# A change to a kernel

A Trainium2 kernel in raw Bass. Each change is traced through the code before it is run; then its result is given, and at the end why.

## The inputs

From the reference program:

~~~python
kernel_name = 'mk_macaron_d1_jaxref_r4_5ff95c'
~~~

The reference program's inputs, by name, type and shape:

~~~text
L0_attn_x: float32 [4, 2048, 256]
L0_attn_W_q: float32 [256, 256]
L0_attn_W_k: float32 [256, 256]
L0_attn_W_v: float32 [256, 256]
L0_attn_W_g: float32 [256, 256]
L0_attn_W_o: float32 [256, 256]
L0_attn_log_decay: float32 [256]
L0_ffn_norm_g: float32 [256]
L0_ffn_norm_b: float32 [256]
L0_ffn_slot_g: float32 [256]
L0_ffn_slot_b: float32 [256]
L0_ffn_scale: float32 [1]
L0_ffn_slot_embeds: float32 [16, 64, 256]
L0_ffn_Wg: float32 [16, 256, 512]
L0_ffn_bg: float32 [16, 512]
L0_ffn_Wu: float32 [16, 256, 512]
L0_ffn_bu: float32 [16, 512]
L0_ffn_Wd: float32 [16, 512, 256]
L0_ffn_bd: float32 [16, 256]
~~~

## The kernel

This version passes the check below. Parts that the changes do not touch are left out, as marked.

~~~python
import math
from collections import namedtuple
from contextlib import ExitStack
import concourse.bass as bass
from concourse import mybir
F32 = mybir.dt.float32
F32R = mybir.dt.float32r
ALU = mybir.AluOpType
ACT = mybir.ActivationFunctionType
AX_X = mybir.AxisListType.X
P = 128
B, T, D = 4, 2048, 256
E, S, F = 16, 64, 512
CHUNK = 32
EPS = 1e-5
KD = D // P
# ... lines 17 to 19 left out
GT = 4
GN = GT * P
NG = T // GN
BANK = 512
# ... lines 24 to 26 left out
AT_ROW_MAX = AT_SLOTS + 4 * KD * SL * B
AT_LOGITS = AT_ROW_MAX + 4 * B * NG * GT
# ... lines 29 to 31 left out
LOGITS_GROUP = 4 * NSC * GN
# ... lines 33 to 40 left out
    def sem(self, name):
        self.named[name] = self.nc.alloc_semaphore(self.tag + name)
        self.sems.append(self.named[name])
        return self.named[name]
# ... lines 45 to 48 left out
class Stage:
    def __init__(self, al, tag):
        self.al, self.tag, self.named = al, tag, {}
    def sb(self, name, shape, offset, dt=F32):
        return self.al.nc.alloc_sbuf_tensor_at(self.al.tag + self.tag + name, shape, dt, offset=offset)
    def row(self, offset, *tensors):
        made = []
        for name, shape, dt in tensors:
            made.append(self.sb(name, shape, offset, dt))
            offset += -(-4 * math.prod(shape[1:]) // 32) * 32
        return made
    def sem(self, name):
        self.named[name] = self.al.sem(self.tag + name)
        return self.named[name]
# ... lines 63 to 69 left out
def pool_wait(pool, c, sem, value, col=0):
    pool.wait_ge(sem, value)
    pool.tensor_tensor(c["pool_carrier"][:, col:col + 1], c["minus_half"][:, 0:1], c["minus_half"][:, 0:1], ALU.add)
def token_places(al, tag):
    st = Stage(al, tag)
    place = AT_EXP + 4 * NSC * GN
    xin = st.row(place, *((f"xin{i}", [P, GT, D], F32) for i in range(2)))
    xT_hi = st.row(place + 12288, *((f"xT_hi{i}", [P, KD, GN], F32R) for i in range(2)))
    xT_lo = st.row(place + 20480, *((f"xT_lo{i}", [P, KD, GN], F32R) for i in range(2)))
    stats0, stats1, mv0, mv1, var_eps0, var_eps1, rstd0, rstd1 = st.row(
        AT_SMALL, ("stats0", [P, GT, 6], F32), ("stats1", [P, GT, 6], F32), ("mv0", [P, GT, 2], F32), ("mv1", [P, GT, 2], F32),
        ("var_eps0", [P, GT], F32), ("var_eps1", [P, GT], F32), ("rstd0", [P, GT], F32), ("rstd1", [P, GT], F32))
    return Tokens(xin, xT_hi, xT_lo, (stats0, stats1), (mv0, mv1), (var_eps0, var_eps1), (rstd0, rstd1))
def first_tokens(al, c, tag, tk, x_in, banks):
# ... lines 84 to 92 left out
    def statistics(dve):
        dve.wait_ge(loaded[0], DMA)
        for t in range(GT):
            dve.bn_stats(tk.stats[0][:, t, :], tk.xin[0][:, t, :]).then_inc(stats_done, 1)
        dve_wait(dve, c, stats_done, GT)
        for t in range(GT):
            dve.bn_aggr(tk.mv[0][:, t, :], tk.stats[0][:, t, :]).then_inc(mv_done, 1)
    def scale(pool):
        pool_wait(pool, c, mv_done, GT)
        pool.tensor_scalar(tk.var_eps[0][:, :], tk.mv[0][:, :, 1], 1.0 + EPS, EPS * EPS, ALU.mult, ALU.add).then_inc(var_done, 1)
        pool.wait_ge(var_done, 1)
        pool.tensor_tensor(tk.rstd[0][:, :], tk.var_eps[0][:, :], c["minus_half"][:, 0:GT], ALU.pow).then_inc(rstd_done, 1)
    def normalize(dve):
        dve.wait_ge(rstd_done, 1)
        dve.wait_ge(mv_done, GT)
        for t in range(GT):
            dve.tensor_scalar(tk.xin[0][:, t, :], tk.xin[0][:, t, :], tk.mv[0][:, t, 0:1], tk.rstd[0][:, t:t + 1],
                              ALU.subtract, ALU.mult).then_inc(xn_done, 1)
    def transpose(pe):
        pe.wait_ge(xn_done, GT)
        for k in range(KD):
            for t in range(GT):
                mm = pe.transpose(banks[k][:, t * P:(t + 1) * P], tk.xin[0][:, t, k * P:(k + 1) * P], c["ident"][:, :])
            mm.then_inc(tr_done, 1)
    def hi(act):
        for k in range(KD):
            act.wait_ge(tr_done, k + 1)
            act.activation(tk.xT_hi[0][:, k, :], banks[k][:, :], ACT.Copy).then_inc(hi_done, 1)
    def lo(dve, k):
        dve.wait_ge(hi_done, k + 1)
        dve.tensor_tensor(tk.xT_lo[0][:, k, :], banks[k][:, :], rd(tk.xT_hi[0][:, k, :]), ALU.subtract).then_inc(lo_done, 1)
    return FirstTokens(load, all_loaded, statistics, scale, normalize, transpose, hi, lo)
def setup_stage(nc, c, prm, mask_dram, tk):
    with ExitStack() as ctx:
        al = Scope(nc, ctx, "su_")
# ... lines 128 to 133 left out
        stats, mv = al.sb("stats", [P, NSC, 6]), al.sb("mv", [P, NSC, 2])
        var_eps, rstd = al.sb("var_eps", [P, NSC]), al.sb("rstd", [P, NSC])
        banks = [al.ps(f"bank{i}", [P, BANK]) for i in range(8)]
        tr, tokens_tr, small = banks[0:KD * HB], banks[KD * HB:KD * HB + KD], banks[KD * HB + KD]
        ps_shift = banks[KD * HB + KD + 1]
# ... lines 139 to 149 left out
        tokens = first_tokens(al, c, "next_", tk, prm["x"], tokens_tr)
# ... lines 151 to 157 left out
        def _(sp):
# ... lines 159 to 162 left out
            tokens.load(sp, 0)
# ... lines 164 to 170 left out
            tokens.load(sp, 1)
            sp.wait_ge(mask_done, 2)
            sp.dma_start(mask_dram, mask[:, :]).then_inc(mask_stored, DMA)
            tokens.all_loaded(sp)
# ... lines 175 to 177 left out
        def _(pool):
# ... lines 179 to 186 left out
            pool.tensor_scalar(var_eps[:, :], mv[:, :, 1], 1.0, EPS, ALU.mult, ALU.add).then_inc(var_done, 1)
            pool.wait_ge(var_done, 1)
            pool.wait_ge(const_done, 3)
            pool.tensor_tensor(rstd[:, :], var_eps[:, :], c["minus_half"][:, 0:NSC], ALU.pow).then_inc(rstd_done, 1)
            tokens.scale(pool)
# ... lines 192 to 206 left out
        def _(dve):
# ... lines 208 to 217 left out
            for t in range(NSC):
                if t % PER == 0:
                    dve.wait_ge(emb_loaded[t // PER], DMA)
                dve.bn_stats(stats[:, t, :], emb[:, t, :]).then_inc(stats_done, 1)
            for t in range(NSC):
                dve.wait_ge(stats_done, t + 1)
                dve.bn_aggr(mv[:, t, :], stats[:, t, :]).then_inc(mv_done, 1)
# ... lines 225 to 231 left out
            tokens.statistics(dve)
# ... lines 233 to 238 left out
            for t in range(NSC):
                dve.tensor_scalar(emb[:, t, :], emb[:, t, :], mv[:, t, 0:1], rstd[:, t:t + 1],
                                  ALU.subtract, ALU.mult).then_inc(emb_done, 1)
            tokens.normalize(dve)
# ... lines 243 to 247 left out
            for k in range(KD):
                tokens.lo(dve, k)
# ... lines 250 to 255 left out
        def _(pe):
# ... lines 257 to 263 left out
            tokens.transpose(pe)
# ... lines 265 to 278 left out
        def _(act):
# ... lines 280 to 285 left out
            for n in range(KD * HB):
                k, half = half_of(n)
                act.wait_ge(tr_done, n + 1)
                act.activation(plain[:, k, half], tr[n][:, :], ACT.Copy).then_inc(plain_done, 1)
            for n in range(KD * HB):
                k, half = half_of(n)
                act.wait_ge(weights_done, n + 1)
                act.activation(c["emb_hi"][:, k, half], weights[:, k, half], ACT.Copy).then_inc(hi_done, 1)
            tokens.hi(act)
            act.wait_ge(bias_tr, 1)
            act.activation(c["biases"][:, :], small[:, 0:2 * E * KF], ACT.Copy).then_inc(bias_done, 1)
def route_stage(c, al, tk, banks, experts, x_in, x_stored, slots, neg_row_max, logits_dram, xn_dram, inv_dram):
    lt = al.sb("lt", [P, NG, NSC, GN], AT_LOGITS)
    et = al.sb("et", [P, NSC, GN], AT_EXP)
    place = AT_EXP + 4 * NSC * GN
    xin, xT_hi, xT_lo, stats, mv, var_eps, rstd = tk
    over_chunks = al.sb("over_chunks", [P, 2, GN], place + 8192)
    xback = al.row(AT_PARTS, *((f"xback{i}", [P, GT, D], F32) for i in range(2)))
    xs_hi = al.row(AT_PARTS + 8192, *((f"xs_hi{i}", [P, D], F32R) for i in range(2)))
    xs_lo = al.row(AT_PARTS + 10240, *((f"xs_lo{i}", [P, D], F32R) for i in range(2)))
    e_hi = al.row(AT_PARTS + 12288, *((f"e_hi{i}", [P, SL], F32R) for i in range(2)))
    e_lo = al.row(AT_PARTS + 20480, *((f"e_lo{i}", [P, SL], F32R) for i in range(2)))
    inv_rows = al.sb("inv_rows", [P, SL], AT_PARTS + 28672)
    gmax, gsum, neg_max, tsum, inv, minus_mean0, minus_mean1, offset0, offset1 = al.row(
# ... lines 310 to 312 left out
    minus_mean, offset = (minus_mean0, minus_mean1), (offset0, offset1)
    xT = al.sb("xT", [P, KD, GN], AT_SMALL + 2048)
    ps_l, ps_t, ps_s = banks[0:2], banks[2:4], banks[4:8]
# ... lines 316 to 344 left out
    def exists(b, g, ahead):
        return not isinstance(b, int) or b * NG + g + ahead <= LAST
    def row_bank(b, g):
        if isinstance(b, int) and b == 0 and g < NG - 2:
            return ps_s[g]
        return ps_t[0] if exists(b, g, 2) else ps_l[(g + 1) % 2]
    def group_behind(b, g, lag):
        return (b, g - lag) if g >= lag else (b - 1, g - lag + NG)
    def pool_makes_lo(b, g):
        return (isinstance(b, int) and b == 0) or g in (0, NG - 1)
# ... lines 355 to 358 left out
    def wait_normalized(eng, i, b, g):
        if isinstance(b, int) and b == 0 and g < 2:
# ... lines 361 to 363 left out
    def wait_lo(eng, b, g):
        if isinstance(b, int) and b == 0:
# ... lines 366 to 424 left out
    def pool_program(pool):
        def norm_scale(i, par):
            pool_wait(pool, c, mv_done, GT * (i + 1))
            pool.tensor_scalar(var_eps[par][:, :], mv[par][:, :, 1], 1.0 + EPS, EPS * EPS,
                               ALU.mult, ALU.add).then_inc(var_done, 1)
            pool.wait_ge(var_done, i + 1)
            pool.tensor_tensor(rstd[par][:, :], var_eps[par][:, :], c["minus_half"][:, 0:GT],
                               ALU.pow).then_inc(rstd_done, 1)
        def norm_offset(i, par, count):
            pool.tensor_scalar(minus_mean[par][:, :], mv[par][:, :, 0], -1.0, 0.0, ALU.mult, ALU.add).then_inc(minus_done, 1)
            pool.wait_ge(rstd_done, i + 1)
            pool.wait_ge(minus_done, count)
            pool.tensor_tensor(offset[par][:, :], minus_mean[par][:, :], rstd[par][:, :], ALU.mult).then_inc(offset_done, 1)
# ... lines 438 to 450 left out
        def transposed_lo(i, par):
            for k in range(KD):
                pool.wait_ge(xT_hi_done, KD * i + k + 1)
                pool.tensor_tensor(xT_lo[par][:, k, :], xT[:, k, :], rd(xT_hi[par][:, k, :]),
# ... lines 455 to 458 left out
        def emit(b, fill, drain):
            first = isinstance(b, int) and b == 0
# ... lines 461 to 489 left out
    def dve_program(dve):
        for s, count in ((lo_by_dve, KD), (stats_done, GT), (mv_done, GT), (xn_done, 1), (tsum_done, 1), (e_lo_done, 1), (scaled, 3)):
            dve.sem_inc(s, count)
        def token_stats(i, par):
            if not (isinstance(i, int) and i < 2):
                dve.wait_ge(x_loaded[par], DMA * (i // 2))
            for t in range(GT):
                dve.bn_stats(stats[par][:, t, :], xin[par][:, t, :]).then_inc(stats_done, 1)
            dve_wait(dve, c, stats_done, GT * (i + 1))
            for t in range(GT):
                dve.bn_aggr(mv[par][:, t, :], stats[par][:, t, :]).then_inc(mv_done, 1)
        def transposed_lo(i, par, k):
            dve.wait_ge(xT_hi_done, KD * i + k + 1)
            dve.tensor_tensor(xT_lo[par][:, k, :], ps_t[k][:, :], rd(xT_hi[par][:, k, :]),
# ... lines 504 to 532 left out
        def exp_lo(j, t, h):
            n = HB * (GT * j + t) + h
            dve.wait_ge(e_hi_done, n + 1)
            dve.tensor_tensor(e_lo[t % 2][:, h * BANK:(h + 1) * BANK], ps_t[h][:, :],
                              rd(e_hi[t % 2][:, h * BANK:(h + 1) * BANK]), ALU.subtract).then_inc(e_lo_done, 1)
        def normalize(i):
            dve.wait_ge(rstd_done, i + 1)
            dve.wait_ge(mv_done, GT * (i + 1))
            for t in range(GT):
                last = dve.tensor_scalar(xin[i][:, t, :], xin[i][:, t, :], mv[i][:, t, 0:1],
                                         rstd[i][:, t:t + 1], ALU.subtract, ALU.mult)
# ... lines 544 to 646 left out
    def act_program(act):
        def transposed_hi(i, par, k, keep):
            act.wait_ge(xT_tr, KD * i + k + 1)
            if keep:
                act.activation(xT[:, k, :], ps_t[k][:, :], ACT.Copy)
            act.activation(xT_hi[par][:, k, :], ps_t[k][:, :], ACT.Copy).then_inc(xT_hi_done, 1)
        def normalize(b, g, par, tiles=range(GT)):
            if exists(b, g, 2) and act_normalizes(b, g):
                for t in tiles:
                    if t == 0:
                        act.wait_ge(offset_done, by_act(b, g))
                    last = act.activation(xin[par][:, t, :], xin[par][:, t, :], ACT.Identity, bias=offset[par][:, t:t + 1],
                                          scale=rstd[par][:, t:t + 1])
# ... lines 660 to 673 left out
        def emit(b, fill, drain):
            for g in range(NG):
# ... lines 676 to 733 left out
                if drain:
                    for t in range(GT):
                        act.wait_ge(dispatched, 1 + GT * j + t)
                        for h in range(HB):
                            act.wait_ge(e_tr, 1 + HB * (GT * j + t) + h + 1)
                            act.activation(e_hi[t % 2][:, h * BANK:(h + 1) * BANK], ps_t[h][:, :],
                                           ACT.Copy).then_inc(e_hi_done, 1)
# ... lines 741 to 769 left out
    def pe_program(pe):
        def transpose_tokens(i, par, b, g):
            wait_normalized(pe, i, b, g)
            for k in range(KD):
                for t in range(GT):
                    mm = pe.transpose(ps_t[k][:, t * P:(t + 1) * P], xin[par][:, t, k * P:(k + 1) * P],
                                      c["ident"][:, :])
                mm.then_inc(xT_tr, 1)
        def logits(b, g, i, par, sc, start_of_phase):
# ... lines 779 to 783 left out
            for k in range(KD):
                pe.matmul(ps_l[sc % 2][:, :], c["emb_hi"][:, k, cols], xT_hi[par][:, k, :], start=k == 0, stop=False)
                pe.matmul(ps_l[sc % 2][:, :], c["emb_hi"][:, k, cols], xT_lo[par][:, k, :], start=False, stop=False)
                mm = pe.matmul(ps_l[sc % 2][:, :], c["emb_lo"][:, k, cols], xT_hi[par][:, k, :],
# ... lines 788 to 794 left out
        def transpose_exp(j, g, t, fill, halves=range(HB)):
            for h in halves:
                for n in range(BANK // P):
                    mm = pe.transpose(ps_t[h][:, n * P:(n + 1) * P],
# ... lines 799 to 820 left out
        def emit(b, fill, drain):
            for g in range(NG):
                i = b * NG + g
                j = i - NG
                begin = isinstance(b, int) and b == 0 and g == 0
# ... lines 826 to 915 left out
def expert_stage(nc, c, al, banks, route, combine, prm, slots, eout, neg_row_max, max_rows_dram):
    R = B * S
    GU, DN = [P, KD, F], [P, KF, D]
    raw0 = al.row(AT_EXP, ("raw_g0", GU, F32), ("raw_u0", GU, F32), ("raw_d0", DN, F32))
    raw1 = al.row(AT_EXP + 12288, ("raw_g1", GU, F32), ("raw_u1", GU, F32), ("raw_d1", DN, F32))
    gu0 = al.row(AT_EXP + 24576, ("hi_g0", GU, F32R), ("hi_u0", GU, F32R), ("lo_g0", GU, F32R), ("lo_u0", GU, F32R))
    gu1 = al.row(AT_LOGITS + 3 * LOGITS_GROUP, ("hi_g1", GU, F32R), ("hi_u1", GU, F32R), ("lo_g1", GU, F32R), ("lo_u1", GU, F32R))
    dn = al.row(AT_LOGITS + 2 * LOGITS_GROUP, ("hi_d0", DN, F32R), ("lo_d0", DN, F32R), ("hi_d1", DN, F32R), ("lo_d1", DN, F32R))
    raw = {n: (raw0[i], raw1[i]) for i, n in enumerate("gud")}
    hi = {"g": (gu0[0], gu1[0]), "u": (gu0[1], gu1[1]), "d": (dn[0], dn[2])}
    lo = {"g": (gu0[2], gu1[2]), "u": (gu0[3], gu1[3]), "d": (dn[1], dn[3])}
    in_hi0, in_lo0 = al.row(AT_EXP + 40960, ("in_hi0", [P, KD, R], F32R), ("in_lo0", [P, KD, R], F32R))
    in_hi1, in_lo1 = al.row(AT_PARTS, ("in_hi1", [P, KD, R], F32R), ("in_lo1", [P, KD, R], F32R))
    in_hi, in_lo = (in_hi0, in_hi1), (in_lo0, in_lo1)
    gel = al.row(AT_PARTS + 4096, *((f"gel{q}", [P, KF, R], F32) for q in range(2)))
    h_hi = al.row(AT_PARTS + 12288, *((f"h_hi{q}", [P, KF, R], F32R) for q in range(2)))
    h_lo = al.row(AT_PARTS + 20480, *((f"h_lo{q}", [P, KF, R], F32R) for q in range(2)))
    bd = al.row(AT_PARTS + 28672, *((f"bd{q}", [P, D], F32) for q in range(2)))
    max_parts, max_rows = al.row(AT_PARTS + 30720, ("max_parts", [P, 2, B * NG * GT], F32R), ("max_rows", [P, P], F32))
    ps_h, ps_o, ps_m = banks[0:4], banks[4:6], banks[6]
    max_hi_done, max_lo_done, max_tr, max_out, max_stored = (
        al.sem(n) for n in ("max_hi_done", "max_lo_done", "max_tr", "max_out", "max_stored"))
# ... lines 938 to 955 left out
    def down_parts(pool, q, e):
        pool.tensor_scalar(hi["d"][q][:, :, :], raw["d"][q][:, :, :], 1.0, 0.0, ALU.mult, ALU.add).then_inc(down_hi, 1)
        pool.wait_ge(down_hi, e + 1)
        pool.tensor_tensor(lo["d"][q][:, :, :], raw["d"][q][:, :, :], rd(hi["d"][q][:, :, :]),
# ... lines 960 to 967 left out
    def first_gate_lo(dve):
        dve.wait_ge(first_hi, 1)
        dve.tensor_tensor(lo["g"][0][:, :, :], raw["g"][0][:, :, :], rd(hi["g"][0][:, :, :]), ALU.subtract).then_inc(gate_lo, 1)
    def first_up_lo(pool):
        pool.wait_ge(first_hi, 2)
        pool.tensor_tensor(lo["u"][0][:, :, :], raw["u"][0][:, :, :], rd(hi["u"][0][:, :, :]), ALU.subtract).then_inc(up_lo, 1)
# ... lines 974 to 976 left out
    def slots_hi(act, e, q):
        act.activation(in_hi[q][:, :, :].rearrange("p k (b s) -> p k b s", s=S), slots[:, :, e, :, :],
                       ACT.Copy).then_inc(in_hi_done, 1)
# ... lines 980 to 985 left out
    def second_gate_up(act):
        act.wait_ge(gate_up_loaded[1], 2 * DMA)
        for n in "gu":
            act.activation(hi[n][1][:, :, :], raw[n][1][:, :, :], ACT.Copy).then_inc(gate_up_hi, 1)
    def gate_parts_lo(dve, e, q):
        dve.wait_ge(gate_up_hi, 2 * e - 1)
        dve.tensor_tensor(lo["g"][q][:, :, :], raw["g"][q][:, :, :], rd(hi["g"][q][:, :, :]), ALU.subtract).then_inc(gate_lo, 1)
# ... lines 993 to 1000 left out
    def sp_program(sp):
# ... lines 1002 to 1006 left out
        def emit(pair, first):
            for q in range(2):
# ... lines 1009 to 1013 left out
                load_bias(e - 2, q, isinstance(pair, int) and pair == 1)
# ... lines 1015 to 1025 left out
    def pool_program(pool):
        def emit(pair, first):
            for q in range(1 if first else 0, 2):
# ... lines 1029 to 1032 left out
                pool.tensor_tensor(lo["u"][q][:, :, :], raw["u"][q][:, :, :], rd(hi["u"][q][:, :, :]),
# ... lines 1034 to 1040 left out
    def act_program(act):
        def weights_hi(e, pair, q):
            act.wait_ge(gate_up_loaded[q], 2 * DMA * (pair + 1))
            act.wait_ge(hidden_mm, KF * (e - 1))
            for n in "gu":
                act.activation(hi[n][q][:, :, :], raw[n][q][:, :, :], ACT.Copy).then_inc(gate_up_hi, 1)
            slots_hi(act, e, q)
        act.wait_ge(route["last_slots_done"], KD * HB)
        def emit(pair, first, last):
            for q in range(2):
# ... lines 1051 to 1062 left out
                act.activation(h_hi[q][:, :, :], gel[q][:, :, :], ACT.Copy).then_inc(h_hi_done, 1)
        slots_hi(act, 1, 1)
        act.wait_ge(route["row_max_done"], B * NG)
        act.activation(max_parts[:, 0, :], neg_row_max[:, :, :, :].rearrange("p b g t -> p (b g t)"), ACT.Copy).then_inc(max_hi_done, 1)
        emit(0, True, False)
        act.wait_ge(max_tr, 1)
        act.activation(max_rows[:, :], ps_m[:, 0:P], ACT.Copy).then_inc(max_out, 1)
# ... lines 1070 to 1114 left out
    def pe_program(pe):
        def hidden(e, q, first):
# ... lines 1117 to 1119 left out
            for f in range(KF):
# ... lines 1121 to 1123 left out
                for i, n in enumerate("gu"):
                    out = ps_h[f][:, i * R:(i + 1) * R]
                    for k in range(KD):
                        pe.matmul(out, hi[n][q][:, k, cols], in_hi[q][:, k, :], start=k == 0, stop=False)
                        pe.matmul(out, hi[n][q][:, k, cols], in_lo[q][:, k, :], start=False, stop=False)
                        mm = pe.matmul(out, lo[n][q][:, k, cols], in_hi[q][:, k, :], start=False, stop=k == KD - 1)
                mm.then_inc(hidden_mm, 1)
        def down(e, q, first):
# ... lines 1132 to 1135 left out
            for r in range(R // P):
                out, rows = ps_o[q][:, r * D:(r + 1) * D], slice(r * P, (r + 1) * P)
                for f in range(KF):
                    pe.matmul(out, h_hi[q][:, f, rows], hi["d"][q][:, f, :], start=f == 0, stop=False)
                    pe.matmul(out, h_hi[q][:, f, rows], lo["d"][q][:, f, :], start=False, stop=False)
                    mm = pe.matmul(out, h_lo[q][:, f, rows], hi["d"][q][:, f, :], start=False, stop=f == KF - 1)
# ... lines 1142 to 1162 left out
def combine_stage(nc, c, al, banks, experts, x_in, x_out, logits_dram, max_rows_dram, eout, stored, following):
# ... lines 1164 to 1175 left out
    lt = [al.sb("lt0", [P, NSC, GN], first_place), al.sb("lt1", [P, NSC, GN], AT_LOGITS + 3 * LOGITS_GROUP)]
    e_hi = al.sb("e_hi", [P, NSC, GN], AT_EXP, F32R)
    e_lo = al.sb("e_lo", [P, NSC, GN], AT_EXP + 24576, F32R)
    xin0, xin1, xout0, xout1 = al.row(AT_LOGITS + 2 * LOGITS_GROUP, *((n, [P, GT, D], F32) for n in ("xin0", "xin1", "xout0", "xout1")))
    xin, xout = (xin0, xin1), (xout0, xout1)
    eo = al.sb("eo", [P, 2, NSC, W], AT_SLOTS, F32R)
    max_rows = [al.sb("max_rows0", [P, GN], first_place + 16384, F32R), al.sb("max_rows1", [P, GN], AT_EXP + 16384, F32R)]
    ones = al.sb("ones", [P, P], first_place + 18432, F32R)
    half_inv = [al.sb(f"half_inv{t}", [P, 1], first_place + 18944 + 32 * t) for t in range(GT)]
    ps_y, ps_e, ps_r = banks[0:4], (banks[7], banks[4]), (banks[6], banks[5])
# ... lines 1186 to 1191 left out
    att = following(banks[5:7]) if following else None
# ... lines 1193 to 1204 left out
    def exists(b, g, ahead):
        return not isinstance(b, int) or b * NG + g + ahead <= LAST
    def known(b, g):
        return b * NG + g if isinstance(b, int) else B * NG
    def ahead_of(b):
        return att is not None and isinstance(b, int) and b == B - 1
# ... lines 1211 to 1228 left out
        for sc in range(begin, end):
# ... lines 1230 to 1239 left out
    def sp_program(sp):
# ... lines 1241 to 1247 left out
        for done in (experts["gate_lo"], experts["up_lo"], experts["down_lo"]):
            sp.wait_ge(done, E)
# ... lines 1250 to 1302 left out
        for sc in range(NSC - 1):
# ... lines 1304 to 1318 left out
    def dve_program(dve):
# ... lines 1320 to 1333 left out
        for sc in range(NSC):
# ... lines 1335 to 1338 left out
        def emit(b):
            for g in range(NG):
                i = b * NG + g
                n = known(b, g)
                for sc in range(NSC):
# ... lines 1344 to 1354 left out
                    if ahead_of(b):
                        if (g, sc) in ((1, 4), (1, 6), (2, 1), (2, 3)):
                            att.statistics(dve, 2 * g - 2 + (sc in (3, 6)))
# ... lines 1358 to 1361 left out
    def act_program(act):
        def slot_out_hi(b, par, sc):
            act.activation(eo[:, par, sc, 0:D], eout[:, b, sc, :], ACT.Copy).then_inc(eo_hi_done, 1)
# ... lines 1365 to 1375 left out
        def hi_part(n, par, sc, first):
# ... lines 1377 to 1383 left out
            act.activation(e_hi[:, sc, :], src, ACT.Copy).then_inc(hi_done, 1)
        act.wait_ge(experts["in_lo_done"], E)
        for done in (experts["gate_lo"], experts["up_lo"], experts["down_lo"]):
            act.wait_ge(done, E)
# ... lines 1388 to 1460 left out
                    for sc in range(TAIL, NSC):
                        if t == 0:
                            lo_ready(i, sc)
                        mm = by_lo(i, bpar, t, sc)
                    mm.then_inc(mixed, 1)
                    if ahead_of(b) and g == NG - 1 and t < KD:
                        att.transpose(pe, t)
        batches(pe, emit)
    return FirstGroup(load_first, make_ones, first_shifts, first_spread), \
        (sp_program, pool_program, dve_program, act_program, pe_program)
def attention_places(al, tag):
    st = Stage(al, tag)
    after_outputs = AT_SLOTS + 2 * 4 * GT * D
    free = AT_EXP + 40960
    xout = st.row(AT_SLOTS, *((f"xout{i}", [P, GT, D], F32) for i in range(2)))
    base0, base1, xT_hi1, xT_lo1, xT1, qT, v, gate0, sc = st.row(
        after_outputs, ("base0", [P, GT, D], F32), ("base1", [P, GT, D], F32), ("xT_hi1", [P, KD, GN], F32R),
        ("xT_lo1", [P, KD, GN], F32R), ("xT1", [P, KD, GN], F32), ("qT", [P, KD, GN], F32), ("v", [P, GT, D], F32),
        ("gate0", [P, KD, GN], F32), ("sc", [P, GT, P], F32))
    raw = st.row(AT_LOGITS, *((f"raw_{n}", [P, KD, D], F32) for n in "qkvgo"))
# ... lines 1481 to 1486 stand in the diff
        free + 16384, ("mask", [P, P], F32), ("xin0", [P, GT, D], F32), ("xn0", [P, GT, D], F32), ("xT0", [P, KD, GN], F32), ("xT_hi0", [P, KD, GN], F32R),
        ("stats", [P, GT, 6], F32), ("mv0", [P, GT, 2], F32), ("mv1", [P, GT, 2], F32), ("var_eps", [P, GT], F32),
# ... lines 1489 to 1495 stand in the diff
    x_loaded = [al.sem(f"n_x_loaded{i}") for i in range(2)]
    names = ("w_tr", "w_hi_done", "w_lo_done", "stats_done", "mv_done",
             "var_done", "rstd_done", "minus_done", "offset_done", "xn_done", "xT_tr", "xT_out", "xT_hi_done", "xT_lo_done")
    (w_tr, w_hi_done, w_lo_done, stats_done, mv_done,
     var_done, rstd_done, minus_done, offset_done, xn_done, xT_tr, xT_out, xT_hi_done, xT_lo_done) = (al.sem("n_" + n) for n in names)
    jobs = [(n, k) for n in "mvgo" for k in range(KD)]
    raw = pl.raw
    def load_tokens(sp, i):
        sp.wait_ge(x_stored[i], DMA)
        sp.dma_start(pl.xin[i][:, :, :], x_g[i]).then_inc(x_loaded[i], DMA)
        if i == 0:
            sp.dma_start(pl.mask[:, :], mask_dram).then_inc(mask_loaded, DMA)
    def load_weights(sp, names):
        for n in names:
            sp.dma_start(raw[n][:, :, :], prm["W_" + n].rearrange("(k p) d -> p k d", p=P)).then_inc(w_loaded, DMA)
    def all_loaded(sp):
        sp.wait_ge(x_loaded[1], DMA)
        sp.wait_ge(mask_loaded, DMA)
    def statistics(dve, t):
        if t == 0:
            dve.wait_ge(x_loaded[0], DMA)
        dve.bn_stats(pl.stats[:, t, :], pl.xin[0][:, t, :]).then_inc(stats_done, 1)
        if t == GT - 1:
            dve_wait(dve, c, stats_done, GT)
            for t in range(GT):
                dve.bn_aggr(pl.mv[0][:, t, :], pl.stats[:, t, :]).then_inc(mv_done, 1)
    def scale(pool):
        pool_wait(pool, c, mv_done, GT)
        pool.tensor_scalar(pl.var_eps[:, :], pl.mv[0][:, :, 1], 1.0, EPS, ALU.mult, ALU.add).then_inc(var_done, 1)
        pool.wait_ge(var_done, 1)
        pool.tensor_tensor(pl.rstd[0][:, :], pl.var_eps[:, :], c["minus_half"][:, 0:GT], ALU.pow).then_inc(rstd_done, 1)
        pool.tensor_scalar(pl.minus_mean[:, :], pl.mv[0][:, :, 0], -1.0, 0.0, ALU.mult, ALU.add).then_inc(minus_done, 1)
        pool.wait_ge(rstd_done, 1)
        pool.wait_ge(minus_done, 1)
        pool.tensor_tensor(pl.offset[:, :], pl.minus_mean[:, :], pl.rstd[0][:, :], ALU.mult).then_inc(offset_done, 1)
    def normalize(act, t):
        if t == 0:
            act.wait_ge(offset_done, 1)
        act.activation(pl.xn[0][:, t, :], pl.xin[0][:, t, :], ACT.Identity, bias=pl.offset[:, t:t + 1],
                       scale=pl.rstd[0][:, t:t + 1]).then_inc(xn_done, 1)
    def weights(pe, n):
# ... lines 1537 to 1540 left out
        for m in range(2):
            w, k = jobs[2 * n + m]
            cols = slice(k * P, (k + 1) * P)
            for j in range(KD):
                if w == "m":
                    mm = pe.matmul(banks[n % 2][:, m * D:(m + 1) * D], raw["q"][:, j, cols], raw["k"][:, j, :],
                                   start=j == 0, stop=j == KD - 1)
                else:
                    mm = pe.transpose(banks[n % 2][:, m * D + j * P:m * D + (j + 1) * P], raw[w][:, j, cols], c["ident"][:, :])
        mm.then_inc(w_tr, 1)
    def weights_hi(act, n):
        act.wait_ge(w_tr, n + 1)
        for m in range(2):
            w, k = jobs[2 * n + m]
            act.activation(pl.w_hi[w][:, k, :], banks[n % 2][:, m * D:(m + 1) * D], ACT.Copy).then_inc(w_hi_done, 1)
    def weights_lo(dve, n):
        dve.wait_ge(w_hi_done, 2 * (n + 1))
        for m in range(2):
            w, k = jobs[2 * n + m]
            dve.tensor_tensor(pl.w_lo[w][:, k, :], banks[n % 2][:, m * D:(m + 1) * D], rd(pl.w_hi[w][:, k, :]),
                              ALU.subtract).then_inc(w_lo_done, 1)
    def transpose(pe, k):
        pe.wait_ge(xn_done, GT)
        pe.wait_ge(w_lo_done, 6 + 2 * k)
        for t in range(GT):
            mm = pe.transpose(banks[k][:, t * P:(t + 1) * P], pl.xn[0][:, t, k * P:(k + 1) * P], c["ident"][:, :])
        mm.then_inc(xT_tr, 1)
    def tokens_hi(act, k):
        act.wait_ge(xT_tr, k + 1)
        act.activation(pl.xT[0][:, k, :], banks[k][:, :], ACT.Copy).then_inc(xT_out, 1)
        act.wait_ge(xT_out, k + 1)
        act.activation(pl.xT_hi[0][:, k, :], pl.xT[0][:, k, :], ACT.Copy).then_inc(xT_hi_done, 1)
    def tokens_lo(dve, k):
        dve.wait_ge(xT_hi_done, k + 1)
        dve.tensor_tensor(pl.xT_lo[0][:, k, :], pl.xT[0][:, k, :], rd(pl.xT_hi[0][:, k, :]), ALU.subtract).then_inc(xT_lo_done, 1)
    return AttentionAhead(load_tokens, load_weights, all_loaded, statistics, scale,
                          normalize, weights, weights_hi, weights_lo, transpose, tokens_hi, tokens_lo)
def attention_stage(nc, c, tag, pl, x_in, x_stored, x_out, stored, tk):
    NGR = B * NG
    with ExitStack() as ctx:
        al = Scope(nc, ctx, tag)
# ... lines 1582 to 1596 stand in the diff
            emit(0, 0, False, 2)
            emit(1, 1, True, 2)
            with eng.Fori(1, NGR // 2 - 1) as pair:
                for q in range(2):
                    emit(2 * pair + q, q, True, 2)
            emit(NGR - 2, 0, True, 1)
            emit(NGR - 1, 1, True, 0)
        @block.sync
        def _(sp):
            x_g = x_in.rearrange("b (g t p) d -> (b g) p t d", g=NG, t=GT)
            y_g = x_out.rearrange("b (g t p) d -> (b g) p t d", g=NG, t=GT)
            for s in x_stored:
                sp.wait_ge(s, NGR // 2 * DMA)
            def emit(g, q, before, ahead):
                if ahead == 2:
                    sp.wait_ge(base_done, g + 1)
                    sp.dma_start(xin[q][:, :, :], x_g[g + 2]).then_inc(x_loaded[q], DMA)
                if ahead == 1:
                    for i, s in enumerate(stored):
                        sp.wait_ge(s, 1 + DMA)
                        tokens.load(sp, i)
                if before:
                    sp.wait_ge(y_done, KD * g)
                    sp.dma_start(y_g[g - 1], xout[1 - q][:, :, :]).then_inc(stored[1 - q], DMA)
            groups(sp, emit)
            sp.wait_ge(y_done, KD * NGR)
            sp.dma_start(y_g[NGR - 1], xout[1][:, :, :]).then_inc(stored[1], DMA)
            tokens.all_loaded(sp)
        @block.gpsimd
        def _(pool):
            def norm_scale(g, q):
                pool_wait(pool, c, mv_done, GT * (g + 1))
                pool.tensor_scalar(var_eps[:, :], mv[q][:, :, 1], 1.0, EPS, ALU.mult, ALU.add).then_inc(var_done, 1)
                pool.wait_ge(var_done, g + 1)
                pool.tensor_tensor(rstd[q][:, :], var_eps[:, :], c["minus_half"][:, 0:GT], ALU.pow).then_inc(rstd_done, 1)
            def residual(g, q, first):
                pool.wait_ge(xn_done, g + 1)
                if not first:
                    pool.wait_ge(y_done, KD * (g - 1))
                pool.tensor_tensor(base[q][:, :, :], xin[q][:, :, :], xn[q][:, :, :], ALU.add).then_inc(base_done, 1)
# ... lines 1637 to 1639 left out
            def emit(g, q, before, ahead):
                if ahead >= 1:
                    norm_scale(g + 1, 1 - q)
                    residual(g + 1, 1 - q, not before)
            groups(pool, emit)
            tokens.scale(pool)
        @block.vector
        def _(dve):
            def token_stats(g, q):
                if not (isinstance(g, int) and g == 1):
                    dve.wait_ge(x_loaded[q], DMA * (g // 2))
                for t in range(GT):
                    dve.bn_stats(stats[:, t, :], xin[q][:, t, :]).then_inc(stats_done, 1)
                dve_wait(dve, c, stats_done, GT * (g + 1))
                for t in range(GT):
                    dve.bn_aggr(mv[q][:, t, :], stats[:, t, :]).then_inc(mv_done, 1)
            def normalize(g, q, first):
                dve.wait_ge(rstd_done, g + 1)
# ... lines 1658 to 1663 stand in the diff
                                             rstd[q][:, t:t + 1], ALU.subtract, ALU.mult)
                last.then_inc(xn_done, 1)
            def minus_hi(lo, src, hi, ready, count, done):
                dve.wait_ge(ready, count)
                dve.tensor_tensor(lo, src, rd(hi), ALU.subtract).then_inc(done, 1)
# ... lines 1669 to 1674 stand in the diff
                                  mask[:, :].unsqueeze(1).to_broadcast([P, GT, P]), ALU.mult).then_inc(s_masked, 1)
            def gated(g, q):
                dve.wait_ge(gate_done, KD * (g + 1))
                for k in range(KD):
                    dve.wait_ge(o_mm, KD * g + k + 1)
                    dve.tensor_tensor(o[:, k, :], ps_v[k][:, :], gate[q][:, k, :], ALU.mult).then_inc(o_gated, 1)
            def gated_lo(g):
                for k in range(KD):
                    minus_hi(o_lo[:, k, :], o[:, k, :], o_hi[:, k, :], o_hi_done, KD * g + k + 1, o_lo_done)
            def finish(g, q, first):
                dve.wait_ge(base_done, g + 1)
                if not first:
                    dve.wait_ge(stored[q], 1 + DMA * (g // 2))
                for h in range(KD):
                    dve.wait_ge(y_mm, KD * g + h + 1)
                    dve.tensor_tensor(xout[q][:, 2 * h:2 * h + 2, :], ps_t[h][:, :].rearrange("p (t d) -> p t d", d=D),
                                      base[q][:, 2 * h:2 * h + 2, :], ALU.add).then_inc(y_done, 1)
            for s, count in ((xn_done, 1), (xT_lo_done, KD), (stats_done, GT), (mv_done, GT), (stored[0], 1), (stored[1], 1)):
                dve.sem_inc(s, count)
# ... lines 1694 to 1718 stand in the diff
            def tokens_hi(g, q):
                for k in range(KD):
                    act.wait_ge(xT_tr, KD * g + k + 1)
                    act.activation(xT[q][:, k, :], ps_t[k][:, :], ACT.Copy).then_inc(xT_out, 1)
                for k in range(KD):
                    act.wait_ge(xT_out, KD * g + k + 1)
                    act.activation(xT_hi[q][:, k, :], xT[q][:, k, :], ACT.Copy).then_inc(xT_hi_done, 1)
            def gated_hi(g):
# ... lines 1727 to 1732 stand in the diff
                for k in range(KD):
# ... lines 1734 to 1752 stand in the diff
                pe.matmul(out, a_hi, b_hi, start=start, stop=False)
                pe.matmul(out, a_hi, b_lo, start=False, stop=False)
                return pe.matmul(out, a_lo, b_hi, start=False, stop=stop)
            def transpose_tokens(g, q):
                pe.wait_ge(xn_done, g + 1)
                for k in range(KD):
# ... lines 1759 to 1770 stand in the diff
                    out = banks[t // 2][:, (t % 2) * D:(t % 2 + 1) * D]
                    for k in range(KD):
                        mm = three(out, a_hi[:, k, t * P:(t + 1) * P], a_lo[:, k, t * P:(t + 1) * P],
# ... lines 1774 to 1782 stand in the diff
                        mm = pe.matmul(ps_v[k][:, t * P:(t + 1) * P], v[:, t, cols], sc[:, t, :], start=True, stop=True)
                    mm.then_inc(o_mm, 1)
            def emit(g, q, before, ahead):
# ... lines 1786 to 1812 stand in the diff
                for t in range(GT):
                    cols = slice(t * P, (t + 1) * P)
                    for k in range(KD):
# ... lines 1816 to 1831 stand in the diff
FirstTokens = namedtuple("FirstTokens", "load all_loaded statistics scale normalize transpose hi lo")
def feed_forward(nc, c, tag, prm, tk, x_in, x_stored, x_out, stored, scratch, attention=None):
    with ExitStack() as ctx:
        al = Scope(nc, ctx, tag)
        banks = [al.ps(f"bank{i}", [P, BANK]) for i in range(8)]
        route, experts, combine = Stage(al, "r_"), Stage(al, "e_"), Stage(al, "c_")
        slots = route.sb("slots", [P, KD, E, B, S], AT_SLOTS)
        neg_row_max = route.sb("neg_row_max", [P, B, NG, GT], AT_ROW_MAX)
        eout = experts.sb("eout", [P, B, NSC, D], AT_LOGITS)
        following = (lambda two: attention_ahead(al, c, prm, x_out, stored, scratch["mask"], attention, two)) if attention else None
        first_group, c_programs = combine_stage(nc, c, combine, banks, experts, x_in, x_out, scratch["logits"],
                                                scratch["max_rows"], eout, stored, following)
        first_expert, e_programs = expert_stage(nc, c, experts, banks, route, first_group, prm, slots, eout, neg_row_max,
                                                scratch["max_rows"])
        r_programs = route_stage(c, route, tk, banks, first_expert, x_in, x_stored, slots, neg_row_max, scratch["logits"],
                                 scratch["normalized"], scratch["inverse"])
        block = ctx.enter_context(nc.Block())
# ... lines 1849 to 1873 left out
def macaron_kernel(nc, prm, out):
    with ExitStack() as ctx:
        al = Scope(nc, ctx, "")
# ... lines 1877 to 1880 left out
        scratch = {"logits": nc.dram_tensor("logits", (B * NG, P, NSC, GN), F32, kind="Internal").ap(),
                   "max_rows": nc.dram_tensor("max_rows", (2, B * NG, GN), F32, kind="Internal").ap(),
# ... lines 1883 to 1899 left out
def kernel(**inputs):
# ... lines 1901 to 1906 left out
    for short, name in _INS.items():
        a = _np.ascontiguousarray(inputs[name])
        arrays[f"in_{name}"] = a
        prm[short] = nc.dram_tensor(f"in_{name}", a.shape, _mybir.dt.from_np(a.dtype), kind="ExternalInput").ap()
# ... lines 1911 to 1914 left out
~~~

## The check

Each version is built for the chip and then run in the instruction-level simulator with its race detector on. The run must end, and the outputs must be finite and agree with the reference within bounds. A version can fail by a data race, a semaphore race, a deadlock, NaN or inf, wrong values, a read of memory that it has not written, or a refusal by the build. The simulator fills memory that was never written with NaN and refuses most reads of bytes that still belong to an earlier tile.

## Change 1, to the kernel above

~~~diff
--- before.py
+++ after.py
@@ -1481,6 +1481,7 @@
     xin1, xT_lo0, gate1, o, o_hi, o_lo, xn1 = st.row(
         AT_LOGITS + 10240, ("xin1", [P, GT, D], F32), ("xT_lo0", [P, KD, GN], F32R), ("gate1", [P, KD, GN], F32),
         ("o", [P, KD, GN], F32), ("o_hi", [P, KD, GN], F32R), ("o_lo", [P, KD, GN], F32R), ("xn1", [P, GT, D], F32))
+    z_hi, z_lo = st.row(AT_LOGITS + 3 * LOGITS_GROUP, ("z_hi", [P, KD, GN], F32R), ("z_lo", [P, KD, GN], F32R))
     w_hi = st.row(free, *((f"hi_{n}", [P, KD, D], F32R) for n in "mvgo"))
     w_lo = st.row(free + 8192, *((f"lo_{n}", [P, KD, D], F32R) for n in "mvgo"))
     mask, xin0, xn0, xT0, xT_hi0, stats, mv0, mv1, var_eps, rstd0, rstd1, minus_mean, offset = st.row(
@@ -1489,7 +1490,7 @@
         ("rstd0", [P, GT], F32), ("rstd1", [P, GT], F32), ("minus_mean", [P, GT], F32), ("offset", [P, GT], F32))
     return Attention(dict(zip("qkvgo", raw)), dict(zip("mvgo", w_hi)), dict(zip("mvgo", w_lo)), mask,
                      (xin0, xin1), (xn0, xn1), (base0, base1), xout, (xT_hi0, xT_hi1), (xT_lo0, xT_lo1), (xT0, xT1), qT, v,
-                     (gate0, gate1), sc, o, o_hi, o_lo, stats, (mv0, mv1), var_eps, (rstd0, rstd1), minus_mean, offset)
+                     (gate0, gate1), sc, o, o_hi, o_lo, stats, (mv0, mv1), var_eps, (rstd0, rstd1), minus_mean, offset, z_hi, z_lo)
 def attention_ahead(al, c, prm, x_in, x_stored, mask_dram, pl, banks):
     x_g = x_in.rearrange("b (g t p) d -> (b g) p t d", g=NG, t=GT)
     w_loaded, mask_loaded = al.sem("n_w_loaded"), al.sem("n_mask_loaded")
@@ -1582,15 +1583,16 @@
         w_hi, w_lo, mask, xin, xn, base, xout = pl.w_hi, pl.w_lo, pl.mask, pl.xin, pl.xn, pl.base, pl.xout
         xT_hi, xT_lo, xT, qT, v, gate, sc = pl.xT_hi, pl.xT_lo, pl.xT, pl.qT, pl.v, pl.gate, pl.sc
         o, o_hi, o_lo, stats, mv, var_eps, rstd = pl.o, pl.o_hi, pl.o_lo, pl.stats, pl.mv, pl.var_eps, pl.rstd
+        z_hi, z_lo = pl.z_hi, pl.z_lo
         ps = [al.ps(f"ps{i}", [P, BANK]) for i in range(8)]
         ps_t, ps_q, ps_v, ps_g = ps[0:2], ps[2:4], ps[4:6], ps[6:8]
         x_loaded = [al.sem(f"x_loaded{i}") for i in range(2)]
         names = ("stats_done", "mv_done", "var_done", "rstd_done", "xn_done", "base_done", "xT_tr", "xT_hi_done",
                  "xT_lo_done", "xT_out", "q_mm", "q_out", "gate_mm", "gate_done", "v_mm", "v_out",
-                 "s_mm", "s_masked", "o_mm", "o_gated", "o_hi_done", "o_lo_done", "y_mm", "y_done")
+                 "s_mm", "s_masked", "o_mm", "o_gated", "o_hi_done", "o_lo_done", "y_mm", "y_done", "z_mm", "z_hi_done", "z_lo_done")
         (stats_done, mv_done, var_done, rstd_done, xn_done, base_done, xT_tr, xT_hi_done,
          xT_lo_done, xT_out, q_mm, q_out, gate_mm, gate_done, v_mm, v_out,
-         s_mm, s_masked, o_mm, o_gated, o_hi_done, o_lo_done, y_mm, y_done) = (al.sem(n) for n in names)
+         s_mm, s_masked, o_mm, o_gated, o_hi_done, o_lo_done, y_mm, y_done, z_mm, z_hi_done, z_lo_done) = (al.sem(n) for n in names)
         tokens = first_tokens(al, c, "next_", tk, x_out, ps_q)
         block = ctx.enter_context(nc.Block())
         def groups(eng, emit):
@@ -1658,6 +1660,7 @@
                 dve.wait_ge(mv_done, GT * (g + 1))
                 if not first:
                     dve.wait_ge(xT_tr, KD * (g - 1))
+                    dve.wait_ge(z_mm, KD * (g - 1))
                     dve.wait_ge(base_done, g - 1)
                 for t in range(GT):
                     last = dve.tensor_scalar(xn[q][:, t, :], xin[q][:, t, :], mv[q][:, t, 0:1],
@@ -1669,6 +1672,9 @@
             def tokens_lo(g, q):
                 for k in range(KD):
                     minus_hi(xT_lo[q][:, k, :], xT[q][:, k, :], xT_hi[q][:, k, :], xT_hi_done, KD * g + k + 1, xT_lo_done)
+            def mixed_lo(g):
+                for k in range(KD):
+                    minus_hi(z_lo[:, k, :], ps_v[k][:, :], z_hi[:, k, :], z_hi_done, KD * g + k + 1, z_lo_done)
             def scores(g):
                 dve.wait_ge(s_mm, g + 1)
                 dve.tensor_tensor(sc[:, :, :], ps_g[0][:, :].rearrange("p (t n) -> p t n", n=P),
@@ -1694,25 +1700,27 @@
             def emit(g, q, before, ahead):
                 if ahead >= 1:
                     token_stats(g + 1, 1 - q)
+                else:
+                    tokens.statistics(dve)
+                if before:
+                    mixed_lo(g - 1)
                 if ahead >= 1:
                     normalize(g + 1, 1 - q, not before)
-                if ahead == 0:
-                    tokens.statistics(dve)
                 if before:
                     gated(g - 1, 1 - q)
                     gated_lo(g - 1)
+                scores(g)
                 if ahead >= 1:
                     tokens_lo(g + 1, 1 - q)
                 else:
                     tokens.normalize(dve)
                 if before:
                     finish(g - 1, 1 - q, isinstance(g, int) and g <= 2)
-                scores(g)
             groups(dve, emit)
-            tokens.lo(dve, 0)
             gated(NGR - 1, 1)
             gated_lo(NGR - 1)
-            tokens.lo(dve, 1)
+            for k in range(KD):
+                tokens.lo(dve, k)
             finish(NGR - 1, 1, False)
         @block.scalar
         def _(act):
@@ -1727,6 +1735,10 @@
                 for k in range(KD):
                     act.wait_ge(o_gated, KD * g + k + 1)
                     act.activation(o_hi[:, k, :], o[:, k, :], ACT.Copy).then_inc(o_hi_done, 1)
+            def mixed_hi(g):
+                for k in range(KD):
+                    act.wait_ge(z_mm, KD * g + k + 1)
+                    act.activation(z_hi[:, k, :], ps_v[k][:, :], ACT.Copy).then_inc(z_hi_done, 1)
             for s in (xT_out, xT_hi_done):
                 act.sem_inc(s, KD)
             def emit(g, q, before, ahead):
@@ -1734,19 +1746,21 @@
                     act.wait_ge(q_mm, KD * g + k + 1)
                     act.activation(qT[:, k, :], ps_q[k][:, :], ACT.Copy).then_inc(q_out, 1)
                 if before:
-                    gated_hi(g - 1)
+                    mixed_hi(g - 1)
                 for k in range(KD):
                     act.wait_ge(gate_mm, KD * g + k + 1)
                     act.activation(gate[q][:, k, :], ps_g[k][:, :], ACT.Sigmoid).then_inc(gate_done, 1)
+                if before:
+                    gated_hi(g - 1)
                 if ahead >= 1:
                     tokens_hi(g + 1, 1 - q)
-                for h in range(KD):
-                    act.wait_ge(v_mm, KD * g + h + 1)
-                    act.activation(v[:, 2 * h:2 * h + 2, :], ps_v[h][:, :].rearrange("p (t d) -> p t d", d=D),
-                                   ACT.Copy).then_inc(v_out, 1)
             groups(act, emit)
+            for h in range(KD):
+                act.wait_ge(v_mm, h + 1)
+                act.activation(v[:, 2 * h:2 * h + 2, :], ps_q[h][:, :].rearrange("p (t d) -> p t d", d=D),
+                               ACT.Copy).then_inc(v_out, 1)
+            gated_hi(NGR - 1)
             tokens.hi(act)
-            gated_hi(NGR - 1)
         @block.tensor
         def _(pe):
             def three(out, a_hi, a_lo, b_hi, b_lo, start, stop):
@@ -1759,12 +1773,12 @@
                     for t in range(GT):
                         mm = pe.transpose(ps_t[k][:, t * P:(t + 1) * P], xn[q][:, t, k * P:(k + 1) * P], c["ident"][:, :])
                     mm.then_inc(xT_tr, 1)
-            def project(banks, w, q, done):
+            def project(banks, w, b_hi, b_lo, done):
                 for m in range(KD):
                     cols = slice(m * P, (m + 1) * P)
                     for k in range(KD):
                         mm = three(banks[m][:, :], w_hi[w][:, k, cols], w_lo[w][:, k, cols],
-                                   xT_hi[q][:, k, :], xT_lo[q][:, k, :], k == 0, k == KD - 1)
+                                   b_hi[:, k, :], b_lo[:, k, :], k == 0, k == KD - 1)
                     mm.then_inc(done, 1)
             def rows(banks, a_hi, a_lo, w, done):
                 for t in range(GT):
@@ -1774,9 +1788,16 @@
                                    w_hi[w][:, k, :], w_lo[w][:, k, :], k == 0, k == KD - 1)
                     if t % 2:
                         mm.then_inc(done, 1)
+            def mix_tokens(g, q):
+                pe.wait_ge(s_masked, g + 1)
+                for k in range(KD):
+                    for t in range(GT):
+                        mm = pe.matmul(ps_v[k][:, t * P:(t + 1) * P], xn[q][:, t, k * P:(k + 1) * P], sc[:, t, :],
+                                       start=True, stop=True)
+                    mm.then_inc(z_mm, 1)
             def mix_values(g):
                 pe.wait_ge(s_masked, g + 1)
-                pe.wait_ge(v_out, KD * (g + 1))
+                pe.wait_ge(v_out, KD)
                 for k in range(KD):
                     cols = slice(k * P, (k + 1) * P)
                     for t in range(GT):
@@ -1786,27 +1807,20 @@
                 if before:
                     pe.wait_ge(xT_lo_done, KD * (g + 1))
                     pe.wait_ge(q_out, KD * g)
-                project(ps_q, "m", q, q_mm)
+                project(ps_q, "m", xT_hi[q], xT_lo[q], q_mm)
                 if not before:
                     pe.sem_inc(xT_tr, KD)
                 if before:
-                    mix_values(g - 1)
-                    pe.wait_ge(s_masked, g)
-                project(ps_g, "g", q, gate_mm)
+                    mix_tokens(g - 1, 1 - q)
+                project(ps_g, "g", xT_hi[q], xT_lo[q], gate_mm)
+                if before:
+                    pe.wait_ge(z_lo_done, KD * g)
+                    project(ps_v, "v", z_hi, z_lo, o_mm)
+                    if not (isinstance(g, int) and g == 1):
+                        pe.wait_ge(y_done, KD * (g - 1))
                 if ahead >= 1:
-                    if before:
-                        if not (isinstance(g, int) and g == 1):
-                            pe.wait_ge(y_done, KD * (g - 1))
                     pe.wait_ge(xT_out, KD * (g + 1))
                     transpose_tokens(g + 1, 1 - q)
-                if before:
-                    pe.wait_ge(o_gated, KD * g)
-                rows(ps_v, xT_hi[q], xT_lo[q], "v", v_mm)
-                if before:
-                    pe.wait_ge(o_lo_done, KD * g)
-                    if ahead >= 1:
-                        pe.wait_ge(xT_out, KD * (g + 2))
-                    rows(ps_t, o_hi, o_lo, "o", y_mm)
                 pe.wait_ge(gate_done, KD * (g + 1))
                 pe.wait_ge(q_out, KD * (g + 1))
                 pe.wait_ge(xT_out, KD * (g + 1))
@@ -1816,16 +1830,23 @@
                         mm = pe.matmul(ps_g[0][:, cols], xT[q][:, k, cols], qT[:, k, cols],
                                        start=k == 0, stop=k == KD - 1)
                 mm.then_inc(s_mm, 1)
+                if ahead == 0:
+                    rows(ps_q, xT_hi[q], xT_lo[q], "v", v_mm)
+                if before:
+                    pe.wait_ge(o_lo_done, KD * g)
+                    if ahead >= 1:
+                        pe.wait_ge(xT_out, KD * (g + 2))
+                    rows(ps_t, o_hi, o_lo, "o", y_mm)
             groups(pe, emit)
+            mix_values(NGR - 1)
             tokens.transpose(pe)
-            mix_values(NGR - 1)
             pe.wait_ge(o_lo_done, KD * NGR)
             pe.wait_ge(y_done, KD * (NGR - 1))
             rows(ps_t, o_hi, o_lo, "o", y_mm)
 FirstExpert = namedtuple("FirstExpert", "load_first first_gate_up first_gate_lo first_up_lo first_down first_in_hi first_in_lo second_gate_up second_gate_lo")
 FirstGroup = namedtuple("FirstGroup", "load_first make_ones first_shifts first_spread")
 Attention = namedtuple("Attention", "raw w_hi w_lo mask xin xn base xout xT_hi xT_lo xT qT v gate sc o o_hi o_lo "
-                                    "stats mv var_eps rstd minus_mean offset")
+                                    "stats mv var_eps rstd minus_mean offset z_hi z_lo")
 AttentionAhead = namedtuple("AttentionAhead", "load_tokens load_weights all_loaded statistics scale normalize "
                                               "weights weights_hi weights_lo transpose tokens_hi tokens_lo")
 Tokens = namedtuple("Tokens", "xin xT_hi xT_lo stats mv var_eps rstd")
~~~

### Trace

**Step 1. Hunks in order.**
- `attention_places`: new `z_hi`, `z_lo`, [P, 2, 512] F32R each, at `AT_LOGITS + 3 * LOGITS_GROUP`.
- `Attention(...)` gains two trailing fields; the namedtuple at the end gains the same.
- `attention_stage`: names `z_hi, z_lo` and semaphores `z_mm`, `z_hi_done`, `z_lo_done`.
- DVE `normalize`: extra wait on `z_mm`.
- DVE: new `mixed_lo`, from `ps_v` and `z_hi` into `z_lo`.
- DVE `emit` and tail: `scores` earlier, `tokens.statistics` earlier, `tokens.lo` after `gated_lo`.
- ACT: new `mixed_hi`; `gated_hi` after the gate; the per-group `v` copy becomes one final copy from `ps_q`.
- PE: `project` takes operands; new `mix_tokens`; `mix_values` waits `v_out >= KD`; `emit` reordered; `rows(... "v")` only at `ahead == 0`, into `ps_q`; `mix_values` before `tokens.transpose`.

**Step 2. Space.** With E*S = 1024 slots, NSC is 8 and `LOGITS_GROUP` is 16384 bytes. The new row covers AT_LOGITS+49152 to +57344. The `xin1` row ends at 10240 + 7*4096 = 38912. `lt` shows four groups at AT_LOGITS, 65536 bytes; the definition of AT_EXP is left out, so its distance cannot be confirmed, but expert buffers also fill that fourth group beside live AT_EXP buffers. Combine's `lt1` shares these bytes, yet only code inside the attention block touches z. The tuple order `offset, z_hi, z_lo` matches.

**Step 3. Is the algebra the same?** Formerly v = x·w and o[c,n] = Σ_t v[t,c] sc[t,n]. Now `pe.matmul(ps_v[k][:, t*P:...], xn[q][:, t, k*P:...], sc[:, t, :])` gives z[d,n] = Σ_t xn[t,d] sc[t,n], per 128-token block. Then `project(ps_v, "v", z_hi, z_lo, o_mm)` contracts d with `w_hi["v"][:, k, cols]`. `rows` contracted the same partition axis of that weight. o is therefore unchanged, and the three-product split keeps the lo parts. xn is the very tensor whose transpose made xT.

**Step 4. Legality and accumulation.** `mix_tokens` uses F32 on both sides, output 128 columns of one bank. Each of its four matmuls has start=True and nothing accumulates later in it, so clearing the bank's bits is harmless. The Trainium skill's PSUM page says clearing affects bits, not data. `project` keeps one group per bank. In final `rows` two t share a bank, but t=0 ends before t=1 starts. `mixed_lo` has one PSUM input and one SBUF input, writing SBUF.

**Step 5. ps_v (banks 4, 5), trip g=2.** `mix_tokens(1, 1)` overwrites ps_v. The last readers are `gated(0)` on DVE. PE in emit(1) ended with `wait_ge(o_lo_done, 2)`; `o_lo` follows `o_hi_done`, which follows `o_gated`. So those reads are over. Next z_mm reaches 3 and 4; ACT `mixed_hi(1)` waits 3, 4; DVE waits z_hi_done 3, 4, per bank, so ACT and DVE sit on different banks. PE waits `z_lo_done, KD*g` = 4 before rewriting ps_v with o. `gated(1)` waits o_mm 3, 4. A collision is closed by these counts.

**Step 6. z_hi and z_lo reuse.** May ACT overwrite z_hi for group 1 while PE still reads group 0's? ACT waits z_mm=3, incremented by a matmul issued after `project "v"` of group 0; the TensorE page says matmuls start and complete in program order. DVE's reads of old z_hi preceded z_lo_done=2, on which PE waited. z_lo is written behind z_hi_done, hence behind z_mm too. Before the first read, both are written for group 0 in emit(1).

**Step 7. xn.** xn now lives longer. In emit(g) DVE calls `normalize(g+1)`, which waits z_mm ≥ KD*g, meaning groups 0..g-1 are mixed. It overwrites group g-1's buffer. For g=1, z_mm ≥ 2 covers group 0; for g=14, z_mm ≥ 28 covers group 13. The value exactly matches. Group 0's xn comes from the earlier stage; PE waited xn_done for the others in `transpose_tokens`.

**Step 8. sc.** `scores(g)` writes sc after s_mm = g+1, issued on PE after `mix_tokens(g-1)`, whose reads are then complete. `mix_tokens` waits s_masked = g, which also frees ps_g[0] before the gate projection, replacing the removed wait. ps_g[1] was freed by `gate_done` in the previous emit.

**Step 9. ps_t.** Transposes of g+1 follow `y_done >= KD*(g-1)`, which frees group g-2's output. For g=1 no y has been written and `xT_out >= 4` covers the earlier transposes. At g=15 the y wait is still taken, 28, and xT_out 32 is waited, so `rows(ps_t...)` is clear.

**Step 10. Cycle for a middle trip.** PE: q(g), z(g-1), gate(g), o(g-1), transpose(g+1), s(g), y(g-1). ACT: q, z_hi, gate, o_hi, tokens_hi. DVE: stats, z_lo, normalize(g+1), gated, gated_lo, scores(g), tokens_lo(g+1), finish(g-1). Could DVE block on `scores(g)` while PE needs something later? PE before s(g) needs xn_done g+2, gate_done, q_out and y_done KD*(g-1), all earlier in DVE or ACT order. y needs o_lo_done and xT_out(g+2); tokens_hi only needs transposes. Pool `norm_scale(g+1)` sits behind `residual(g)`, needing finish(g-2) from DVE's prior emit. No cycle appears. q(g+1) needs tokens_lo(g+1), already in emit(g).

**Step 11. Other reuse.** gate[1-q] is rewritten by ACT after gate_mm(g+1); PE had waited o_lo_done KD*g, so `gated(g-1)` has read it. o_hi and o_lo are rewritten after o_mm of the later group, issued behind the old y. xT and xT_hi are rewritten after xT_tr(g+1), behind PE's reads of group g-1.

**Step 12. Last trip and tail.** At g=15, `rows(ps_q, ... "v")` follows q_out 32, so ps_q is free. v_mm reaches 1 and 2; ACT waits `h + 1`. `mix_values(15)` waits s_masked 16 and v_out 2, then writes ps_v, freed by o_lo_done 30. `tokens.transpose` then overwrites ps_q after v_out 2, closing that read. It needs `tokens.normalize`, run in DVE's emit(15), whose `scale` on Pool follows `residual(15)`, needing xn_done 16 and finish(13), both from DVE's emit(14). `tokens.statistics` needs loads that SP issued at g=14. DVE then runs gated, gated_lo, tokens.lo; ACT runs v, gated_hi, tokens.hi; PE runs mix, transposes, y. The orders agree, and `finish(15)` gets y_mm last.

**Step 13. Weighing.** No count is off. The riskiest new access is PE reading xn one group longer; `dve.wait_ge(z_mm, KD * (g - 1))` closes it. Residual risk lies in the left-out constants and the semaphore total. The forecast is a pass.

Verdict before the run: it passes the check (chance of passing: 88 in 100).

### Result

The version passed the check. It also gave the right result on a Trainium2 chip.

## Why change 1 passed

A near version failed with a data race:

~~~text
RaceCondition: Single-core race (core 0)
WRITE(at_z_hi_100) without proper synchronization with prior op READ(f1c_xout0_393) that updates a_stored0 to 128, but this WRITE only waited on a_stored0 >= 112. The prior op is SDMA packets on HWDGE queue of SP (qSPDynamicHW) engines 0,1,2,3,4,5,6,7,8,9,10,11,12,13,14,15 (#236 on engine 0).
Prior Instruction I-1157 :  SP DMACopy wait:S[f1c_finished]>=60 out=[dt.float32@x_after_ffn_set+1835008:[[1024, 128], [1, 1024]]] in=[dt.float32@f1c_xout0_393_set:[[1024, 128], [1, 1024]]] queue=qSPDynamicHW mode=Copy oob_is_err=True cce_op=AluOpType.bypass single_packet=False ant_dge_precooked=True  update:S[a_stored0]+=16
[cut]
~~~

From that version to this one:

~~~diff
--- before.py
+++ after.py
@@ -1479,8 +1479,8 @@
         ("gate0", [P, KD, GN], F32), ("sc", [P, GT, P], F32))
     raw = st.row(AT_LOGITS, *((f"raw_{n}", [P, KD, D], F32) for n in "qkvgo"))
-    xin1, xT_lo0, gate1, o, o_hi, o_lo, xn1, z_hi, z_lo = st.row(
+    xin1, xT_lo0, gate1, o, o_hi, o_lo, xn1 = st.row(
         AT_LOGITS + 10240, ("xin1", [P, GT, D], F32), ("xT_lo0", [P, KD, GN], F32R), ("gate1", [P, KD, GN], F32),
-        ("o", [P, KD, GN], F32), ("o_hi", [P, KD, GN], F32R), ("o_lo", [P, KD, GN], F32R), ("xn1", [P, GT, D], F32),
-        ("z_hi", [P, KD, GN], F32R), ("z_lo", [P, KD, GN], F32R))
+        ("o", [P, KD, GN], F32), ("o_hi", [P, KD, GN], F32R), ("o_lo", [P, KD, GN], F32R), ("xn1", [P, GT, D], F32))
+    z_hi, z_lo = st.row(AT_LOGITS + 3 * LOGITS_GROUP, ("z_hi", [P, KD, GN], F32R), ("z_lo", [P, KD, GN], F32R))
     w_hi = st.row(free, *((f"hi_{n}", [P, KD, D], F32R) for n in "mvgo"))
     w_lo = st.row(free + 8192, *((f"lo_{n}", [P, KD, D], F32R) for n in "mvgo"))
~~~

The tightest place is where z lies. `z_hi, z_lo = st.row(AT_LOGITS + 3 * LOGITS_GROUP, ...)` starts at AT_LOGITS+49152 and ends at +57344. Combine's `xin0, xin1, xout0, xout1` row starts at `AT_LOGITS + 2 * LOGITS_GROUP`, +32768, and `xout1` ends at +49152, so z misses both of combine's `xout` buffers, which feed its output stores.

The near version appended z to the `xin1` row: seven earlier tensors end at 38912, so `z_hi` covered 38912 to 43008 and `xout0` covers 40960 to 45056. The message names that pair: the write of `z_hi` against the SP store reading `xout0`. The output offset 1835008 is 14 × 131072, so the store is of group 14, the eighth on `a_stored0`, which brings it to 128; the writer was ordered only behind 112.

In attention, SP waits `NGR // 2 * DMA` = 128, but `mixed_hi(0)` on ACT in trip 1 waits only `z_mm`, and group 0 was prepared ahead. The rule comes from the message and the DMA page: a store's read is surely over once its full semaphore count is reached, and a smaller count does not show it. Combine's `lt1` shares the new place; the race-free run shows its accesses ordered, though their lines are mostly left out. Within attention, `z_mm`, `z_hi_done` and `z_lo_done` order each reuse.

The trace in hindsight. Steps 5 to 8 close the real risks inside attention: `ps_v`, z reuse, `xn` and `sc`. Step 2 gets the bytes right (38912; 49152 to 57344) but leaves the decisive cross-stage question open: "only code inside the attention block touches z" does not order z against earlier users of those bytes, and combine's `xout0` and `xout1` stores were never compared with z. Step 13 therefore named `xn` rather than z's placement as riskiest. Step 2 also rested on left-out constants. The pass settles, for the simulator, the doubt about AT_EXP's distance and `lt1`, and the correct chip result agrees; the semaphore total is settled as well.

To carry over. When a new buffer is placed by byte offset over an earlier stage's memory, list every earlier tensor in that range, including sources of outgoing DMAs, and check that the first writer is ordered behind each store's full semaphore count.
